# A change to a kernel

A Trainium2 kernel in raw Bass. Each change is traced through the code before it is run; then its result is given, and at the end why.

## The inputs

From the reference program:

~~~python
kernel_name = 'mk_gnn_preln_d2_gnn_r8_c8a63d'
~~~

The reference program's inputs, by name, type and shape:

~~~text
x: float32 [12500, 128]
src: int32 [400000]
dst: int32 [400000]
edge_type_8: int32 [400000]
edge_weight: float32 [400000]
L0_gnn_W1: float32 [257, 128]
L0_gnn_b1: float32 [128]
L0_gnn_W2: float32 [128, 128]
L0_gnn_b2: float32 [128]
L0_gnn_U1: float32 [256, 128]
L0_gnn_c1: float32 [128]
L0_gnn_U2: float32 [128, 128]
L0_gnn_c2: float32 [128]
L1_gnn_weight: float32 [4, 128, 128]
L1_gnn_w_comp: float32 [8, 4]
L1_gnn_root_weight: float32 [128, 128]
L1_gnn_bias: float32 [128]
~~~

## The kernel

This version passes the check below. Parts that the changes do not touch are left out, as marked.

~~~python
import concourse.bass as bass
from concourse import mybir
from contextlib import ExitStack
P = 128
GT = 4
# ... lines 6 to 13 stand in the diff
LEAD = 8
QUAD = 4
def after(eng, sem, n):
    if not (isinstance(n, int) and n <= 0):
        eng.wait_ge(sem, n)
def there(k):
    return not (isinstance(k, int) and k < 0)
def gnn(nc, x, dst, first, last, src_cols, dst_cols, next_cols, type_cols, w, W1, b1, W2, b2, U1, c1, U2, c2,
        basis, comp_t, root, bias, out, n_real):
    fp32, bf16, i32 = mybir.dt.float32, mybir.dt.bfloat16, mybir.dt.int32
    ALU, ACT, AX = mybir.AluOpType, mybir.ActivationFunctionType, mybir.AxisListType
    NP, D = x.shape
    NT = NP // P
    ET = src_cols.shape[1]
# ... lines 28 to 33 stand in the diff
    NCH = NT // CH
    CW = CH * P
    CA = 4 * P
    MP = 112
    MG = NGRP // MP
    HALF = 2 * GE
# ... lines 40 to 42 left out
    assert NT % (2 * CH) == 0 and 7 * MG * GE // 2 <= NP and NGRP % MP == 0 and D == P and ITERS >= 3 and NCH >= 8
    p_tab = nc.dram_tensor("p_tab", (NP, D), fp32).ap()
    q_tab = nc.dram_tensor("q_tab", (NP + W, D), fp32).ap()
    h2_tab = nc.dram_tensor("h2_tab", (NP, D), fp32).ap()
    marks = nc.dram_tensor("marks", (2, EP), bf16).ap()
    relc_tab = nc.dram_tensor("relc_tab", (P, ET), bf16).ap()
    p_rows = p_tab.rearrange("(t p) d -> p t d", p=P)
    q_rows = q_tab[0:NP, :].rearrange("(t p) d -> p t d", p=P)
# ... lines 51 to 54 left out
    def sem(name):
        return ctx.enter_context(nc.semaphore(name))
    def tensors(stack, tag=""):
        def sb(name, shape, dt):
            return stack.enter_context(nc.sbuf_tensor(name + tag, shape, dt))
        def ps(name, shape):
            return stack.enter_context(nc.psum_tensor(name + tag, shape, fp32))
        return sb, ps
    def row(v):
        return v.rearrange("(a n) -> a n", a=1)
    def col(v):
        return v.rearrange("(n a) -> n a", a=1)
    def flat(v):
        return v.rearrange("p a d -> p (a d)")
    def pairs(eng, step, lead=1):
# ... lines 70 to 72 left out
        with eng.Fori(lead, NCH // 2 - 1) as i:
            for u in range(2):
                step(i, u)
# ... lines 76 to 88 stand in the diff
        b16 = work[:, 2 * n:2 * n + 3 * n // 2].bitcast(bf16)
        return dI, pI, b16[:, 0:n], b16[:, n:2 * n], b16[:, 2 * n:3 * n]
    def marks_sync(sp, m, base_b):
        dI, pI, cont, lowm, relb = m
        rows = dst[0:EP].rearrange("(p e) -> p e", p=MP)
        sp.dma_start(dI[0:MP, 1:MG * GE + 1], dst[1:EP + 1].rearrange("(p e) -> p e", p=MP)).then_inc(dst_loaded, 16)
        sp.dma_start(dI[0:MP, 0:1], rows[:, 0:1], allow_slow_non_contiguous=True).then_inc(prev_loaded, 16)
        sp.dma_start(base_b[:, :], first.partition_broadcast(P)).then_inc(base_loaded, 16)
    def marks_sync_store(sp, m, wide=False):
        dI, pI, cont, lowm, relb = m
        sp.wait_ge(mark_step, 4 if wide else 3)
        sp.dma_start(marks[0, :].rearrange("(p e) -> p e", p=MP), relb[0:MP, :]).then_inc(marks_stored, 16)
        sp.dma_start(marks[1, :].rearrange("(p e) -> p e", p=MP), lowm[0:MP, :]).then_inc(marks_stored, 16)
# ... lines 102 to 110 left out
    def marks_vector(dve, m, wide=False):
        dL = m[0][0:MP, :]
        cont, lowm, relb = (v[0:MP, :] for v in m[2:5])
        dI, pI = dL[:, 1:MG * GE + 1], dL[:, 0:MG * GE]
        g3 = lambda v: v.rearrange("p (g e) -> p g e", e=GE)
        base = g3(dI)[:, :, 0:1].to_broadcast([MP, MG, GE])
        dve.wait_ge(dst_loaded, 16)
        dve.wait_ge(prev_loaded, 16)
        nc.vector.tensor_tensor(cont, dI, pI, ALU.is_equal).then_inc(mark_step, 1)
        dve.wait_ge(mark_step, 1)
        nc.vector.tensor_scalar(lowm, cont, -1.0, LOW, ALU.add, ALU.mult).then_inc(mark_step, 1)
        dve.wait_ge(shift_set, 1)
        nc.vector.scalar_tensor_tensor(out=g3(relb), in0=g3(dI), scalar=shift[0:MP, 0:1], in1=base,
                                       op0=ALU.add, op1=ALU.subtract).then_inc(mark_step, 1)
        if wide:
            dve.wait_ge(mark_step, 2)
            last = g3(dI)[:, :, GE - 1:GE].to_broadcast([MP, MG, GE])
            nc.vector.tensor_tensor(g3(cont), g3(dI), last, ALU.not_equal).then_inc(wide_step, 1)
            dve.wait_ge(wide_step, 1)
            nc.vector.tensor_scalar(cont, cont, FAR, W - 0.5, ALU.mult, ALU.add).then_inc(wide_step, 1)
# ... lines 131 to 133 left out
    def marks_vector_places(dve, m, base_b, relc):
        dcol, ncol = m[0][:, 0:ET], m[1][:, 0:ET]
        islast = m[2][:, 0:ET]
        g3 = lambda v: v.rearrange("p (g t) -> p g t", t=GT)
# ... lines 138 to 141 left out
        nc.vector.scalar_tensor_tensor(out=g3(relc), in0=g3(dcol), scalar=shift[:, 0:1],
                                       in1=base_b[:, :].unsqueeze(2).to_broadcast([P, NGRP, GT]),
                                       op0=ALU.add, op1=ALU.subtract).then_inc(cols_step, 1)
    def marks_vector_lasts(dve, m, relc, relL):
        dve.wait_ge(cols_step, 2)
        nc.vector.scalar_tensor_tensor(out=relL[:, :], in0=relc, scalar=1.0, in1=m[2][:, 0:ET],
                                       op0=ALU.add, op1=ALU.mult).then_inc(cols_step, 1)
# ... lines 149 to 151 left out
    with ctx:
        keep, _ = tensors(ctx)
        aggT = keep("aggT", [P, NP + W], fp32)
        ident = keep("ident", [P, P], fp32)
        idx0 = keep("idx0", [P, ET], i32)
        win = keep("win", [1, NGRP], i32)
        lane = keep("lane", [P, W], fp32)
# ... lines 159 to 178 left out
        relL = ekeep("relL", [P, ET], bf16)
        with ExitStack() as ph:
            sb, ps = tensors(ph)
# ... lines 182 to 212 left out
            with nc.Block() as block:
# ... lines 214 to 246 left out
                def _(act):
# ... lines 248 to 251 left out
                    def norm(k):
# ... lines 253 to 255 left out
                        for t in range(CH):
                            ins = nc.scalar.activation(hn[:, k % 2, t, :], xa[:, k * CH + t, :], ACT.Relu,
                                                       bias=nmr[:, k % 2, t:t + 1], scale=rstd[:, k % 2, t:t + 1])
# ... lines 259 to 271 left out
                def _(pe):
                    pe.wait_ge(ident_ready, 1)
                    pe.wait_ge(w1_loaded, 16)
                    def turn(k):
# ... lines 276 to 278 left out
                        for t in range(CH):
                            ins = nc.tensor.transpose(psH[:, k % 2, t * P:(t + 1) * P], hn[:, k % 2, t, :], ident[:, :])
                        ins.then_inc(h_transposed, 1)
                    def project(k):
# ... lines 283 to 285 left out
                        for t in range(CH):
                            a = k * CW + t * P
                            ins = nc.tensor.matmul(psP[:, k % 2, t * P:(t + 1) * P], hT[:, a:a + P], w1a[:, :], start=True, stop=True)
                        ins.then_inc(p_done, 1)
# ... lines 290 to 295 left out
                def _(dve):
                    nc.vector.memset(epsc[:, :], EPS).then_inc(eps_ready, 1)
                    def moments(k):
                        dve.wait_ge(x_loaded[k], 16)
                        for t in range(CH):
                            ins = nc.vector.bn_stats(stat[:, k % 2, t, :], xa[:, k * CH + t, :])
                        ins.then_inc(stats_done, 1)
                        dve.wait_ge(stats_done, k + 1)
                        for t in range(CH):
                            ins = nc.vector.bn_aggr(mv[:, k % 2, t, :], stat[:, k % 2, t, :])
                        ins.then_inc(moments_done, 1)
# ... lines 307 to 315 left out
                    def copy(k):
# ... lines 317 to 319 left out
                        nc.vector.tensor_copy(pr[:, k % 2, :], psP[:, k % 2, 0:CW]).then_inc(p_copied, 1)
# ... lines 321 to 328 left out
                    copy(NCH - 2)
                    copy(NCH - 1)
        consts_loaded = sem("consts_loaded")
# ... lines 332 to 350 stand in the diff
        w1b_loaded = sem("w1b_loaded")
        pad_zeroed = sem("pad_zeroed")
        pad_stored = sem("pad_stored")
        lasts_loaded = sem("lasts_loaded")
        q_done = sem("q_done")
        q_copied = sem("q_copied")
# ... lines 357 to 364 stand in the diff
                def _(pool):
                    pool.dma_reset()
                    for s in sems:
                        pool.sem_clear(s)
        def max_edges(tag, again, wide=False):
            WQ = W + wide
            with ExitStack() as ph:
                sb, ps = tensors(ph, tag)
# ... lines 373 to 382 stand in the diff
                w2 = sb("w2", [P, D], fp32)
                b1c = sb("b1c", [P, 1], fp32)
                b2b = sb("b2b", [P, D], fp32)
# ... lines 386 to 394 stand in the diff
                    w1b = sb("w1b", [P, D], fp32)
                    zrow = sb("zrow", [W, D], fp32)
                    relc = sb("relc", [P, ET], bf16)
# ... lines 398 to 405 stand in the diff
                        if opening:
                            sp.dma_start(w1b[:, :], W1[D:2 * D, :]).then_inc(w1b_loaded, 16)
                            marks_sync(sp, m, base_b)
                            sp.dma_start(ends[:, :], row(last)).then_inc(lasts_loaded, 16)
# ... lines 410 to 412 left out
                            sp.dma_start(q_tab[NP:NP + W, :], zrow[:, :]).then_inc(pad_stored, 16)
                        for s in range(GPI):
                            sp.dma_start(Qw[WQ:WQ + 1, s, :], W1[2 * D:2 * D + 1, :]).then_inc(w1c_loaded, 16)
                        sp.dma_start(w2[:, :], W2).then_inc(consts_loaded, 16)
                        sp.dma_start(b1c[:, :], col(b1)).then_inc(consts_loaded, 16)
                        sp.dma_start(b2b[:, :], b2.partition_broadcast(P)).then_inc(consts_loaded, 16)
                        if wide:
                            sp.dma_start(tail[:, :], row(last)).then_inc(tail_loaded, 16)
                            sp.wait_ge(tail_loaded, 16)
                        if opening:
                            for u in range(2):
# ... lines 424 to 450 stand in the diff
                    @block.gpsimd
# ... lines 452 to 468 stand in the diff
                        if opening:
                            pe.wait_ge(w1b_loaded, 16)
                            for k in range(NCH):
                                if k >= 2:
                                    pe.wait_ge(q_copied, k - 1)
                                for t in range(CH):
                                    a = k * CW + t * P
                                    ins = nc.tensor.matmul(psQ[k % 2][:, t * P:(t + 1) * P], hT[:, a:a + P], w1b[:, :],
                                                           start=True, stop=True)
# ... lines 478 to 531 stand in the diff
                            for k in range(NCH):
                                act.wait_ge(q_done, k + 1)
                                if k >= 2:
                                    act.wait_ge(q_stored[k % 2], 16 * (k // 2))
                                nc.scalar.activation(qrow[k % 2], psQ[k % 2][:, 0:CW], ACT.Copy).then_inc(q_copied, 1)
                                act.wait_ge(q_copied, k + 1)
                                act.dma_start(q_rows[:, k * CH:(k + 1) * CH, :],
                                              qrow[k % 2].rearrange("p (t d) -> p t d", t=CH)).then_inc(q_stored[k % 2], 16)
# ... lines 540 to 596 stand in the diff
                            marks_vector_lasts(dve, m, relc[:, :], relL)
                            dve.wait_ge(marks_stored, 32)
                            dve.wait_ge(lasts_loaded, 16)
                            nc.vector.tensor_tensor(ends[:, :], ends[:, :], win[:, :], ALU.subtract).then_inc(pass_step, 1)
# ... lines 601 to 605 left out
                            nc.vector.tensor_scalar(npass[0:1, 0:1], npass[0:1, 0:1], 1.0, None, ALU.add).then_inc(pass_step, 1)
                            dve.wait_ge(pass_step, 4)
# ... lines 608 to 637 stand in the diff
                sb, _ = tensors(ph, tag)
                if relL is None:
                    spare = hT
                    relL = sb("relLm", [P, ET], bf16)
                else:
                    spare = sb("spare", [P, 7 * MG * GE // 2], fp32)
                relc = sb("relcm", [P, ET], bf16)
                base_b = sb("basem", [P, NGRP], i32)
                m = marks_memory(spare[:, :])
                with nc.Block() as block:
                    @block.sync
                    def _(sp):
                        marks_sync(sp, m, base_b)
                        marks_sync_store(sp, m, wide)
# ... lines 652 to 654 left out
                    def _(dve):
                        step = 0 if wide else W
                        nc.vector.tensor_scalar(win[0:1, :], win[0:1, :], float(step), float(NP), ALU.add, ALU.min).then_inc(win_moved, 1)
                        nc.vector.tensor_scalar(shift[:, :], shift[:, :], -float(step), None, ALU.add).then_inc(shift_set, 1)
                        marks_vector(dve, m, wide)
                        marks_vector_places(dve, m, base_b, relc[:, :])
                        marks_vector_lasts(dve, m, relc[:, :], relL)
        def enter():
            for eng in (nc.sync, nc.gpsimd, nc.tensor, nc.scalar, nc.vector):
                eng.nop(nofuse=True)
        def passes():
            return nc.values_load(npass[0:1, 0:1], min_val=1, max_val=NP // W + 1)
        max_edges("", False)
        more = passes()
        with nc.If(more > 1):
            enter()
            clear(mark_sems + edge_sems)
            move_windows("_w", relL, True)
            max_edges("_w", False, True)
            with nc.Fori(1, more):
                clear(mark_sems + edge_sems)
                move_windows("_a", relL)
# ... lines 677 to 680 left out
        xa = xkeep("xa", [P, NT, D], fp32)
        with ExitStack() as ph:
            sb, ps = tensors(ph)
            u1 = sb("u1", [P, 2, D], fp32)
            u2 = sb("u2", [P, D], fp32)
            rootw = sb("rootw", [P, D], fp32)
# ... lines 687 to 727 left out
            with nc.Block() as block:
# ... lines 729 to 734 left out
                    def step(i, u):
                        k = 2 * i + u
                        sp.wait_ge(h2_rowed, k + 1)
                        sp.dma_start(h2_rows[:, bass.ds(k * CH, CH), :],
                                     hr2[:, u, :].rearrange("p (t d) -> p t d", t=CH)).then_inc(h2_stored[u], 16)
# ... lines 740 to 743 left out
                def _(pe):
                    pe.wait_ge(wts_loaded, 16 * len(loads))
                    def first_layer(k):
                        after(pe, y1_relu, k)
                        for a, n in ((0, CA), (CA, CW - CA)):
                            nc.tensor.matmul(psY[:, a:a + n], u1[:, 0, :], hT[:, bass.ds(k * CW + a, n)], start=True, stop=False)
                            ins = nc.tensor.matmul(psY[:, a:a + n], u1[:, 1, :], aggT[:, bass.ds(k * CW + a, n)], start=False, stop=True)
                        ins.then_inc(y1_done, 1)
                    def second_layer(k):
                        pe.wait_ge(y1_relu, k + 1)
                        after(pe, x1_added, k)
                        for t in range(CH):
                            ins = nc.tensor.matmul(psX[:, t * P:(t + 1) * P], y1[:, t * P:(t + 1) * P], u2[:, :],
                                                   start=True, stop=True)
                        ins.then_inc(y2_done, 1)
                    def turn(k, u):
                        pe.wait_ge(normed2, k + 1)
                        after(pe, h2_relu, k)
                        for t in range(CH):
                            ins = nc.tensor.transpose(psA[:, t * P:(t + 1) * P], hn2[:, u, t, :], ident[:, :])
                        ins.then_inc(h2_transposed, 1)
                    def root_term(k):
                        pe.wait_ge(h2_relu, k + 1)
                        after(pe, root_kept, k)
                        for a, n in ((0, CA), (CA, CW - CA)):
                            ins = nc.tensor.matmul(psR[:, a:a + n], rootw[:, :], hs2[:, a:a + n], start=True, stop=True)
                        ins.then_inc(root_done, 1)
                    def step(i, u):
                        k = 2 * i + u
                        first_layer(k)
                        if there(k - 3):
                            root_term(k - 3)
                        second_layer(k)
                        if there(k - 2):
                            turn(k - 2, u)
# ... lines 779 to 785 left out
                def _(act):
# ... lines 787 to 806 left out
                    def keep_root(k):
                        act.wait_ge(root_done, k + 1)
                        nc.scalar.activation(aggT[:, bass.ds(k * CW, CW)], psR[:, 0:CW], ACT.Identity,
                                             bias=biasc[:, 0:1]).then_inc(root_kept, 1)
                    def step(i, u):
                        k = 2 * i + u
                        update(k)
                        if there(k - 1):
                            square(k - 1, 1 - u)
                        if there(k - 3):
                            keep_root(k - 3)
                        if there(k - 1):
                            deviation(k - 1)
                        if there(k - 2):
                            relu(k - 2, u, i - 1)
# ... lines 822 to 860 left out
                    def step(i, u):
                        k = 2 * i + u
                        update(k, u)
                        if there(k - 1):
                            scale(k - 1, 1 - u)
                        variance(k)
                        if isinstance(k, int) and k == 1:
                            dve.wait_ge(x_again, 16)
# ... lines 869 to 884 left out
        def sum_edges(tag):
            with ExitStack() as ph:
                sb, ps = tensors(ph, tag)
# ... lines 888 to 900 left out
                V = sb("V", [P, NB, D], fp32)
# ... lines 902 to 907 left out
                S = sb("S", [P, 2, GT, NB, W], fp32)
                A = sb("A", [P, 2, NB, W], fp32)
# ... lines 910 to 924 left out
                        def step(i, s):
                            k = GPL * i + s
                            if s % QUAD == 0:
                                pool.wait_ge(l1_idx_ready, (GPL // QUAD) * i + s // QUAD + 1)
                                pool.nop(nofuse=True)
                            if there(k - GPL):
                                pool.wait_ge(summed, k - GPL + 1)
                                pool.nop(nofuse=True)
                            for j in range(GT):
                                pool.indirect_dma_start(G[:, s, j, :], None, h2_tab,
                                                        bass.IndirectOffsetOnAxis(ap=idxs[:, s, j:j + 1], axis=0)
                                                        ).then_inc(l1_gathered[s], 16)
# ... lines 937 to 958 left out
                        def step(i, s):
                            k = GPL * i + s
                            sums(i, s)
                            if there(k - 1):
                                bases(k - 1, (s + 1) % 2)
# ... lines 964 to 967 left out
                        def step(i, s):
                            k, b = GPL * i + s, s % 2
                            act.wait_ge(summed, k + 1)
                            if there(k - 2):
                                act.wait_ge(based, k - 1)
                            nc.scalar.activation(A[:, b, :, :].rearrange("p b w -> p (b w)"), psA[:, b, 0:NB * W],
                                                 ACT.Copy).then_inc(sums_copied, 1)
# ... lines 975 to 979 left out
                        def indices(i, s):
                            k = GPL * i + s
                            if there(k - GPL):
                                for n in range(s, s + QUAD):
                                    dve.wait_ge(l1_gathered[n], 16 * GT * i)
                            dve.nop(nofuse=True)
                            nc.vector.tensor_copy(idxs[:, s:s + QUAD, :].rearrange("p s j -> p (s j)"),
                                                  idx0[:, bass.ds(k * GT, QUAD * GT)]).then_inc(l1_idx_ready, 1)
# ... lines 988 to 1012 left out
                        def add(k, b):
                            dve.wait_ge(based, k + 1)
                            after(dve, l1_added, k)
                            dve.nop(nofuse=True)
                            r0 = dve.value_load(win[0:1, bass.ds(k, 1)], min_val=0, max_val=NP)
                            to = aggT[:, bass.ds(r0, W)]
                            nc.vector.tensor_tensor(to, psV[:, b, 0:W], to, ALU.add).then_inc(l1_added, 1)
                        for s in range(0, LEAD, QUAD):
                            indices(0, s)
                        def step(i, s):
                            k = GPL * i + s
                            if s % QUAD == 0 and not (isinstance(k, int) and k + LEAD >= NGRP):
                                indices(i + (s + LEAD) // GPL, (s + LEAD) % GPL)
                            if s % GPI == 0:
                                coefs(2 * i + s // GPI)
                            select(i, s)
                            if there(k - 2):
                                add(k - 2, s % 2)
# ... lines 1031 to 1069 left out
                    def step(i, u):
                        k = 2 * i + u
                        if there(k - 2):
                            act.wait_ge(ra_transposed, k - 1)
                        nc.scalar.activation(ra[:, u, :], aggT[:, bass.ds(k * CW, CW)], ACT.Relu).then_inc(ra_done, 1)
# ... lines 1075 to 1077 left out
                    def step(i, u):
                        k = 2 * i + u
                        pe.wait_ge(ra_done, k + 1)
                        if there(k - 2):
                            pe.wait_ge(x2_done, k - 1)
                        for t in range(CH):
                            ins = nc.tensor.transpose(psT[:, u, t * P:(t + 1) * P], ra[:, u, t * P:(t + 1) * P], ident[:, :])
                        ins.then_inc(ra_transposed, 1)
# ... lines 1086 to 1088 left out
                    def step(i, u):
                        k = 2 * i + u
                        dve.wait_ge(ra_transposed, k + 1)
                        xc = xa[:, bass.ds(k * CH, CH), :]
                        nc.vector.tensor_tensor(xc, psT[:, u, 0:CW].rearrange("p (t d) -> p t d", t=CH), xc, ALU.add).then_inc(x2_done, 1)
# ... lines 1094 to 1096 left out
                    def step(i, u):
                        k = 2 * i + u
                        sp.wait_ge(x2_done, k + 1)
                        sp.dma_start(out_rows[:, bass.ds(k * CH, CH), :], xa[:, bass.ds(k * CH, CH), :]).then_inc(out_stored, 16)
# ... lines 1101 to 1120 left out
    ins = {
        'x': np.pad(x, ((0, n_pad - n), (0, 0))), 'dst': np.pad(dst_pad, (1, 0), constant_values=-1),
        'first': dst_pad[::GE], 'last': dst_pad[GE - 1::GE], 'src_cols': columns(padded(src, 0)), 'dst_cols': columns(dst_pad),
        'next_cols': columns(np.pad(dst_pad, (0, 1), constant_values=-1)[1:]), 'type_cols': columns(padded(kind, 0)),
        'w': padded(w, 0),
        'W1': L0_gnn_W1, 'b1': L0_gnn_b1, 'W2': L0_gnn_W2, 'b2': L0_gnn_b2, 'U1': L0_gnn_U1, 'c1': L0_gnn_c1,
# ... lines 1127 to 1138 left out
~~~

## The check

Each version is built for the chip and then run in the instruction-level simulator with its race detector on. The run must end, and the outputs must be finite and agree with the reference within bounds. A version can fail by a data race, a semaphore race, a deadlock, NaN or inf, wrong values, a read of memory that it has not written, or a refusal by the build. The simulator fills memory that was never written with NaN and refuses most reads of bytes that still belong to an earlier tile.

## Change 1, to the kernel above

~~~diff
--- before.py
+++ after.py
@@ -6,8 +6,9 @@
 GE = GT * P
 GPI = 8
 TPI = GT * GPI
-AHEAD = 5
-HOT = 2
+PPI = GPI // 2
+AHEAD = 3
+HOT = 1
 LOGW = 6
 W = 1 << LOGW
 GPL = 16
@@ -28,6 +29,7 @@
     EP = ET * P
     ITERS = ET // TPI
     NGRP = ITERS * GPI
+    NPAIR = NGRP // 2
     NB, _, _ = basis.shape
     NR = comp_t.shape[1]
     CH = 7
@@ -76,13 +78,13 @@
         for u in range(2):
             step(NCH // 2 - 1, u)
     def sweep(eng, step):
-        for s in range(GPI):
-            step(0, s)
+        for q in range(PPI):
+            step(0, q)
         with eng.Fori(1, ITERS - 1) as i:
-            for s in range(GPI):
-                step(i, s)
-        for s in range(GPI):
-            step(ITERS - 1, s)
+            for q in range(PPI):
+                step(i, q)
+        for q in range(PPI):
+            step(ITERS - 1, q)
     def marks_memory(work):
         n = MG * GE
         dI, pI = work[:, 0:n + 1].bitcast(i32), work[:, n:2 * n].bitcast(i32)
@@ -332,19 +334,17 @@
         w1c_loaded = sem("w1c_loaded")
         agg_zeroed = sem("agg_zeroed")
         idx_ready = sem("idx_ready")
-        gathered = [sem(f"gathered{n}") for n in range(GPI)]
-        qwin_loaded = [sem(f"qwin_loaded{n}") for n in range(GPI)]
+        gathered = [sem(f"gathered{n}") for n in range(PPI)]
+        qwin_loaded = [sem(f"qwin_loaded{n}") for n in range(PPI)]
         places_loaded = [sem(f"places_loaded{n}") for n in range(GPI // 2)]
         masks_loaded = [sem(f"masks_loaded{n}") for n in range(GPI // 2)]
         wgt_loaded = [sem(f"wgt_loaded{n}") for n in range(GPI // 2)]
         onehot_ready = sem("onehot_ready")
-        z_done = sem("z_done")
+        fore_done = sem("fore_done")
         relu_done = sem("relu_done")
-        msg_done = sem("msg_done")
         scanned = sem("scanned")
-        back_done = sem("back_done")
+        rear_done = sem("rear_done")
         picks_ready = sem("picks_ready")
-        picked = sem("picked")
         added = sem("added")
         tail_loaded = sem("tail_loaded")
         place_ready = sem("place_ready")
@@ -357,8 +357,8 @@
         q_stored = [sem(f"q_stored{n}") for n in range(2)]
         pass_step = sem("pass_step")
         edge_sems = [tail_loaded, place_ready, consts_loaded, w1c_loaded, agg_zeroed, idx_ready, *gathered, *qwin_loaded, *places_loaded,
-                     *masks_loaded, *wgt_loaded, onehot_ready, z_done, relu_done, msg_done, scanned, back_done,
-                     picks_ready, picked, added]
+                     *masks_loaded, *wgt_loaded, onehot_ready, fore_done, relu_done, scanned, rear_done,
+                     picks_ready, added]
         def clear(sems):
             with nc.Block() as block:
                 @block.gpsimd
@@ -373,10 +373,10 @@
                 G = sb("G", [P, GPI, GT, D], fp32)
                 Qw = sb("Qw", [WQ + 1, GPI, D], fp32)
                 oh = sb("oh", [WQ + 1, GPI, GE], fp32)
-                Z = sb("Z", [P, 2, GE], fp32)
-                R = sb("R", [P, 2, GE], fp32)
-                O = sb("O", [P, 2, GE], fp32)
-                E = sb("E", [P, 2, GT, W], fp32)
+                Z = sb("Z", [P, HALF], fp32)
+                R = sb("R", [P, 2, HALF], fp32)
+                O = sb("O", [P, HALF], fp32)
+                E = sb("E", [P, 2 * GT, W], fp32)
                 pl = sb("pl", [WQ, GPI // 2, HALF], bf16)
                 mk = sb("mk", [P, GPI // 2, HALF], bf16)
                 idxs = sb("idxs", [P, GPI, GT], i32)
@@ -386,9 +386,9 @@
                 place = sb("place", [P, 1], fp32)
                 if wide:
                     tail = sb("tail", [1, NGRP], i32)
-                psZ = ps("psZ", [P, 2, GE])
-                psM = ps("psM", [P, 2, GE])
-                psB = ps("psB", [P, 2, GE])
+                psZ = ps("psZ", [P, HALF])
+                psM = ps("psM", [P, HALF])
+                psB = ps("psB", [P, HALF])
                 psE = ps("psE", [P, 2, GE])
                 opening = not again and not wide
                 if opening:
@@ -398,8 +398,8 @@
                     base_b = sb("base_b", [P, NGRP], i32)
                     ends = sb("ends", [1, NGRP], i32)
                     m = marks_memory(work[:, :])
-                    qrow = [flat(Z[:, :, :])[:, 0:CW], flat(O[:, :, :])[:, 0:CW]]
-                    psQ = [flat(psM[:, :, :]), flat(psB[:, :, :])]
+                    qrow = [Z[:, 0:CW], O[:, 0:CW]]
+                    psQ = [psM, psB]
                 with nc.Block() as block:
                     @block.sync
                     def _(sp):
@@ -424,27 +424,26 @@
                                 sp.wait_ge(q_stored[u], 16 * (NCH // 2))
                             sp.wait_ge(pad_stored, 16)
                             sp.wait_ge(marks_stored, 32)
-                        def step(i, s):
-                            k = GPI * i + s
-                            if there(k - GPI):
-                                sp.wait_ge(z_done, k - GPI + 1 + (s % 2 == 0))
+                        def step(i, q):
+                            p = PPI * i + q
+                            if there(p - PPI):
+                                sp.wait_ge(fore_done, p - PPI + 1)
                             sp.nop(nofuse=True)
-                            r0 = sp.value_load(win[0:1, bass.ds(k, 1)], min_val=0, max_val=NP)
-                            sp.dma_start(Qw[0:W, s, :], q_tab[bass.ds(r0, W), :]).then_inc(qwin_loaded[s], 16)
-                            if wide:
-                                r1 = sp.value_load(tail[0:1, bass.ds(k, 1)], min_val=0, max_val=NP)
-                                sp.dma_start(Qw[W:WQ, s, :], q_tab[bass.ds(r1, 1), :]).then_inc(qwin_loaded[s], 16)
-                            if s % 2 == 0:
-                                h = s // 2
-                                sp.dma_start(oh[WQ:WQ + 1, s:s + 2, :].rearrange("p a e -> p (a e)"),
-                                             row(w)[:, bass.ds(k * GE, HALF)]).then_inc(wgt_loaded[h], 16)
-                                if there(k - GPI):
-                                    sp.wait_ge(scanned, k - GPI + 3)
-                                    sp.nop(nofuse=True)
-                                sp.dma_start(pl[:, h, :], marks[0, bass.ds(k * GE, HALF)].partition_broadcast(WQ)
-                                             ).then_inc(places_loaded[h], 16)
-                                sp.dma_start(mk[:, h, :], marks[1, bass.ds(k * GE, HALF)].partition_broadcast(P)
-                                             ).then_inc(masks_loaded[h], 16)
+                            for u in range(2):
+                                r0 = sp.value_load(win[0:1, bass.ds(2 * p + u, 1)], min_val=0, max_val=NP)
+                                sp.dma_start(Qw[0:W, 2 * q + u, :], q_tab[bass.ds(r0, W), :]).then_inc(qwin_loaded[q], 16)
+                                if wide:
+                                    r1 = sp.value_load(tail[0:1, bass.ds(2 * p + u, 1)], min_val=0, max_val=NP)
+                                    sp.dma_start(Qw[W:WQ, 2 * q + u, :], q_tab[bass.ds(r1, 1), :]).then_inc(qwin_loaded[q], 16)
+                            sp.dma_start(oh[WQ:WQ + 1, 2 * q:2 * q + 2, :].rearrange("p a e -> p (a e)"),
+                                         row(w)[:, bass.ds(p * HALF, HALF)]).then_inc(wgt_loaded[q], 16)
+                            if there(p - PPI):
+                                sp.wait_ge(scanned, p - PPI + 2)
+                                sp.nop(nofuse=True)
+                            sp.dma_start(pl[:, q, :], marks[0, bass.ds(p * HALF, HALF)].partition_broadcast(WQ)
+                                         ).then_inc(places_loaded[q], 16)
+                            sp.dma_start(mk[:, q, :], marks[1, bass.ds(p * HALF, HALF)].partition_broadcast(P)
+                                         ).then_inc(masks_loaded[q], 16)
                         sweep(sp, step)
                         if opening:
                             marks_sync_end(sp, relc[:, :])
@@ -452,17 +451,18 @@
                     def _(pool):
                         if opening:
                             pool.memset(zrow[:, :], 0.0).then_inc(pad_zeroed, 1)
-                        def step(i, s):
-                            k = GPI * i + s
-                            pool.wait_ge(idx_ready, k + 1)
+                        def step(i, q):
+                            p = PPI * i + q
+                            pool.wait_ge(idx_ready, p + 1)
                             pool.nop(nofuse=True)
-                            if there(k - GPI):
-                                pool.wait_ge(z_done, k - GPI + 1)
+                            if there(p - PPI):
+                                pool.wait_ge(fore_done, p - PPI + 1)
                                 pool.nop(nofuse=True)
-                            for j in range(GT):
-                                pool.indirect_dma_start(G[:, s, j, :], None, p_tab,
-                                                        bass.IndirectOffsetOnAxis(ap=idxs[:, s, j:j + 1], axis=0)
-                                                        ).then_inc(gathered[s], 16)
+                            for s in range(2 * q, 2 * q + 2):
+                                for j in range(GT):
+                                    pool.indirect_dma_start(G[:, s, j, :], None, p_tab,
+                                                            bass.IndirectOffsetOnAxis(ap=idxs[:, s, j:j + 1], axis=0)
+                                                            ).then_inc(gathered[q], 16)
                         sweep(pool, step)
                     @block.tensor
                     def _(pe):
@@ -478,54 +478,64 @@
                                 ins.then_inc(q_done, 1)
                         pe.wait_ge(consts_loaded, 48)
                         pe.wait_ge(w1c_loaded, 16 * GPI)
-                        def z(i, s):
-                            k, b = GPI * i + s, s % 2
-                            if there(k - 2):
-                                pe.wait_ge(relu_done, k - 1)
-                            pe.wait_ge(gathered[s], 16 * GT * (i + 1))
-                            for j in range(GT):
-                                nc.tensor.matmul(psZ[:, b, j * P:(j + 1) * P], G[:, s, j, :], ident[:, :], is_transpose=True,
-                                                 start=j == 0, stop=False)
-                            pe.wait_ge(onehot_ready, k + 1)
-                            pe.wait_ge(wgt_loaded[s // 2], 16 * (i + 1))
-                            pe.wait_ge(qwin_loaded[s], (16 + 16 * wide) * (i + 1))
-                            nc.tensor.matmul(psZ[:, b, :], Qw[:, s, :], oh[:, s, :], start=False, stop=True).then_inc(z_done, 1)
-                        def msg(k, b):
-                            pe.wait_ge(relu_done, k + 1)
-                            if there(k - 2):
-                                pe.wait_ge(scanned, k)
-                            nc.tensor.matmul(psM[:, b, :], w2[:, :], Z[:, b, :], start=True, stop=True).then_inc(msg_done, 1)
-                        def back(k, b):
-                            pe.wait_ge(scanned, k + 2)
-                            if there(k - 2):
-                                pe.wait_ge(picks_ready, k - 1)
-                            for j in range(GT):
-                                ins = nc.tensor.transpose(psB[:, b, j * P:(j + 1) * P], R[:, b, j * P:(j + 1) * P], ident[:, :])
-                            ins.then_inc(back_done, 1)
-                        def pick(k, b):
-                            pe.wait_ge(picks_ready, k + 1)
-                            if there(k - 2):
-                                pe.wait_ge(added, k - 1)
-                            for j in range(GT):
-                                ins = nc.tensor.matmul(psE[:, b, 0:W], O[:, b, j * P:(j + 1) * P], E[:, b, j, :],
-                                                       start=j == 0, stop=j == GT - 1)
-                            ins.then_inc(picked, 1)
-                        def step(i, s):
-                            k = GPI * i + s
-                            z(i, s)
-                            if there(k - 1):
-                                msg(k - 1, (s + 1) % 2)
-                            if there(k - 2):
-                                back(k - 2, s % 2)
-                            if there(k - 3):
-                                pick(k - 3, (s + 1) % 2)
+                        def z(i, q):
+                            p = PPI * i + q
+                            if there(p - 1):
+                                pe.wait_ge(relu_done, p)
+                            pe.wait_ge(gathered[q], 16 * 2 * GT * (i + 1))
+                            for u in range(2):
+                                s, a = 2 * q + u, u * GE
+                                for j in range(GT):
+                                    nc.tensor.matmul(psZ[:, a + j * P:a + (j + 1) * P], G[:, s, j, :], ident[:, :], is_transpose=True,
+                                                     start=j == 0, stop=False)
+                                pe.wait_ge(onehot_ready, 2 * p + u + 1)
+                                if u == 0:
+                                    pe.wait_ge(wgt_loaded[q], 16 * (i + 1))
+                                    pe.wait_ge(qwin_loaded[q], 2 * (16 + 16 * wide) * (i + 1))
+                                ins = nc.tensor.matmul(psZ[:, a:a + GE], Qw[:, s, :], oh[:, s, :], start=False, stop=True)
+                            return ins
+                        def msg(p):
+                            pe.wait_ge(relu_done, p + 1)
+                            if there(p - 1):
+                                pe.wait_ge(scanned, p + 1)
+                            for a in (0, GE):
+                                ins = nc.tensor.matmul(psM[:, a:a + GE], w2[:, :], Z[:, a:a + GE], start=True, stop=True)
+                            return ins
+                        def back(p, r):
+                            pe.wait_ge(scanned, p + 2)
+                            if there(p - 1):
+                                pe.wait_ge(picks_ready, p)
+                            for j in range(2 * GT):
+                                ins = nc.tensor.transpose(psB[:, j * P:(j + 1) * P], R[:, r, j * P:(j + 1) * P], ident[:, :])
+                            return ins
+                        def pick(p):
+                            pe.wait_ge(picks_ready, p + 1)
+                            if there(p - 1):
+                                pe.wait_ge(added, 2 * p)
+                            for u in range(2):
+                                for j in range(GT):
+                                    t = u * GT + j
+                                    ins = nc.tensor.matmul(psE[:, u, 0:W], O[:, t * P:(t + 1) * P], E[:, t, :],
+                                                           start=j == 0, stop=j == GT - 1)
+                            return ins
+                        def step(i, q):
+                            p = PPI * i + q
+                            ins = z(i, q)
+                            if there(p - 1):
+                                ins = msg(p - 1)
+                            ins.then_inc(fore_done, 1)
+                            if there(p - 2):
+                                ins = back(p - 2, q % 2)
+                                if there(p - 3):
+                                    ins = pick(p - 3)
+                                ins.then_inc(rear_done, 1)
                         sweep(pe, step)
-                        msg(NGRP - 1, 1)
-                        back(NGRP - 2, 0)
-                        pick(NGRP - 3, 1)
-                        back(NGRP - 1, 1)
-                        pick(NGRP - 2, 0)
-                        pick(NGRP - 1, 1)
+                        msg(NPAIR - 1).then_inc(fore_done, 1)
+                        back(NPAIR - 2, 0)
+                        pick(NPAIR - 3).then_inc(rear_done, 1)
+                        back(NPAIR - 1, 1)
+                        pick(NPAIR - 2).then_inc(rear_done, 1)
+                        pick(NPAIR - 1).then_inc(rear_done, 1)
                     @block.scalar
                     def _(act):
                         if opening:
@@ -540,57 +550,57 @@
                             for u in range(2):
                                 act.wait_ge(q_stored[u], 16 * (NCH // 2))
                         act.wait_ge(consts_loaded, 48)
-                        def step(i, s):
-                            k, b = GPI * i + s, s % 2
-                            act.wait_ge(z_done, k + 1)
-                            if there(k - 2):
-                                act.wait_ge(msg_done, k - 1)
-                            nc.scalar.activation(Z[:, b, :], psZ[:, b, :], ACT.Relu, bias=b1c[:, 0:1]).then_inc(relu_done, 1)
+                        def step(i, q):
+                            p = PPI * i + q
+                            act.wait_ge(fore_done, p + 1)
+                            nc.scalar.activation(Z[:, :], psZ[:, :], ACT.Relu, bias=b1c[:, 0:1]).then_inc(relu_done, 1)
                         sweep(act, step)
                     @block.vector
                     def _(dve):
                         nc.vector.tensor_scalar(place[:, :], pidx[:, :], W - 0.5, None, ALU.min).then_inc(place_ready, 1)
-                        nc.vector.memset(R[:, 1, :], 0.0).then_inc(scanned, 1)
-                        def indices(i, s):
-                            k = GPI * i + s
-                            if there(k - GPI):
-                                dve.wait_ge(gathered[s], 16 * GT * i)
-                            nc.vector.tensor_copy(idxs[:, s, :], idx0[:, bass.ds(k * GT, GT)]).then_inc(idx_ready, 1)
-                        def onehot(i, s):
-                            k, b = GPI * i + s, s % 2
-                            if there(k - GPI):
-                                dve.wait_ge(z_done, k - GPI + 1)
-                            dve.wait_ge(places_loaded[s // 2], 16 * (i + 1))
-                            nc.vector.tensor_scalar(oh[0:WQ, s, :], pl[:, s // 2, b * GE:(b + 1) * GE], place[0:WQ, 0:1], None,
-                                                    ALU.is_equal).then_inc(onehot_ready, 1)
-                        def scan(i, s):
-                            k, b = GPI * i + s, s % 2
-                            dve.wait_ge(masks_loaded[s // 2], 16 * (i + 1))
-                            dve.wait_ge(msg_done, k + 1)
-                            dve.wait_ge(scanned, k + 1)
-                            if there(k - 2):
-                                dve.wait_ge(back_done, k - 1)
-                            nc.vector.tensor_tensor_scan(R[:, b, :], mk[:, s // 2, b * GE:(b + 1) * GE], psM[:, b, :],
-                                                         R[:, 1 - b, GE - 1:GE], ALU.add, ALU.max).then_inc(scanned, 1)
-                        def picks(k, b):
-                            dve.wait_ge(back_done, k + 1)
-                            if there(k - 2):
-                                dve.wait_ge(picked, k - 1)
-                            nc.vector.tensor_tensor(O[:, b, :].rearrange("p (j d) -> p j d", j=GT),
-                                                    psB[:, b, :].rearrange("p (j d) -> p j d", j=GT),
-                                                    b2b[:, :].unsqueeze(1).to_broadcast([P, GT, D]), ALU.add)
-                            nc.vector.tensor_tensor(E[:, b, :, :], lane[:, :].unsqueeze(1).to_broadcast([P, GT, W]),
-                                                    relL[:, bass.ds(k * GT, GT)].unsqueeze(2).to_broadcast([P, GT, W]),
+                        nc.vector.memset(R[:, 1, HALF - P:HALF], 0.0).then_inc(scanned, 1)
+                        def indices(i, q):
+                            p = PPI * i + q
+                            if there(p - PPI):
+                                dve.wait_ge(gathered[q], 16 * 2 * GT * i)
+                            nc.vector.tensor_copy(idxs[:, 2 * q:2 * q + 2, :].rearrange("p s j -> p (s j)"),
+                                                  idx0[:, bass.ds(p * 2 * GT, 2 * GT)]).then_inc(idx_ready, 1)
+                        def onehot(i, q):
+                            p = PPI * i + q
+                            if there(p - PPI):
+                                dve.wait_ge(fore_done, p - PPI + 1)
+                            dve.wait_ge(places_loaded[q], 16 * (i + 1))
+                            for u in range(2):
+                                nc.vector.tensor_scalar(oh[0:WQ, 2 * q + u, :], pl[:, q, u * GE:(u + 1) * GE], place[0:WQ, 0:1], None,
+                                                        ALU.is_equal).then_inc(onehot_ready, 1)
+                        def scan(i, q):
+                            p, r = PPI * i + q, q % 2
+                            dve.wait_ge(masks_loaded[q], 16 * (i + 1))
+                            dve.wait_ge(fore_done, p + 2)
+                            dve.wait_ge(scanned, p + 1)
+                            if there(p - 2):
+                                dve.wait_ge(rear_done, p - 1)
+                            nc.vector.tensor_tensor_scan(R[:, r, :], mk[:, q, :], psM[:, :],
+                                                         R[:, 1 - r, HALF - 1:HALF], ALU.add, ALU.max).then_inc(scanned, 1)
+                        def picks(p):
+                            dve.wait_ge(rear_done, p + 1)
+                            nc.vector.tensor_tensor(O[:, :].rearrange("p (j d) -> p j d", j=2 * GT),
+                                                    psB[:, :].rearrange("p (j d) -> p j d", j=2 * GT),
+                                                    b2b[:, :].unsqueeze(1).to_broadcast([P, 2 * GT, D]), ALU.add)
+                            nc.vector.tensor_tensor(E[:, :, :], lane[:, :].unsqueeze(1).to_broadcast([P, 2 * GT, W]),
+                                                    relL[:, bass.ds(p * 2 * GT, 2 * GT)].unsqueeze(2).to_broadcast([P, 2 * GT, W]),
                                                     ALU.is_equal).then_inc(picks_ready, 1)
-                        def add(k, b):
-                            dve.wait_ge(picked, k + 1)
-                            after(dve, added, k)
-                            dve.nop(nofuse=True)
-                            r0 = dve.value_load(win[0:1, bass.ds(k, 1)], min_val=0, max_val=NP)
-                            to = aggT[:, bass.ds(r0, W)]
-                            nc.vector.tensor_tensor(to, psE[:, b, 0:W], to, ALU.add).then_inc(added, 1)
-                        for s in range(AHEAD):
-                            indices(0, s)
+                        def add(p):
+                            dve.wait_ge(rear_done, p + 2)
+                            for u in range(2):
+                                k = 2 * p + u
+                                after(dve, added, k)
+                                dve.nop(nofuse=True)
+                                r0 = dve.value_load(win[0:1, bass.ds(k, 1)], min_val=0, max_val=NP)
+                                to = aggT[:, bass.ds(r0, W)]
+                                nc.vector.tensor_tensor(to, psE[:, u, 0:W], to, ALU.add).then_inc(added, 1)
+                        for q in range(AHEAD):
+                            indices(0, q)
                         if opening:
                             marks_vector(dve, m)
                             marks_vector_places(dve, m, base_b, relc[:, :])
@@ -608,30 +618,30 @@
                         if not again:
                             nc.vector.memset(aggT[:, 0:NP + W], 0.0).then_inc(agg_zeroed, 1)
                         dve.wait_ge(place_ready, 1)
-                        for s in range(HOT):
-                            onehot(0, s)
+                        for q in range(HOT):
+                            onehot(0, q)
                         dve.wait_ge(consts_loaded, 48)
                         if not again:
                             dve.wait_ge(agg_zeroed, 1)
-                        def step(i, s):
-                            k = GPI * i + s
-                            if not (isinstance(k, int) and k + HOT >= NGRP):
-                                onehot(i + (s + HOT) // GPI, (s + HOT) % GPI)
-                            if not (isinstance(k, int) and k + AHEAD >= NGRP):
-                                indices(i + (s + AHEAD) // GPI, (s + AHEAD) % GPI)
-                            if there(k - 1):
-                                scan(i - (s == 0), (s + GPI - 1) % GPI)
-                            if there(k - 2):
-                                picks(k - 2, s % 2)
-                            if there(k - 3):
-                                add(k - 3, (s + 1) % 2)
+                        def step(i, q):
+                            p = PPI * i + q
+                            if not (isinstance(p, int) and p + HOT >= NPAIR):
+                                onehot(i + (q + HOT) // PPI, (q + HOT) % PPI)
+                            if not (isinstance(p, int) and p + AHEAD >= NPAIR):
+                                indices(i + (q + AHEAD) // PPI, (q + AHEAD) % PPI)
+                            if there(p - 1):
+                                scan(i - (q == 0), (q + PPI - 1) % PPI)
+                            if there(p - 2):
+                                picks(p - 2)
+                            if there(p - 3):
+                                add(p - 3)
                         sweep(dve, step)
-                        scan(ITERS - 1, GPI - 1)
-                        picks(NGRP - 2, 0)
-                        add(NGRP - 3, 1)
-                        picks(NGRP - 1, 1)
-                        add(NGRP - 2, 0)
-                        add(NGRP - 1, 1)
+                        scan(ITERS - 1, PPI - 1)
+                        picks(NPAIR - 2)
+                        add(NPAIR - 3)
+                        picks(NPAIR - 1)
+                        add(NPAIR - 2)
+                        add(NPAIR - 1)
         win_moved = sem("win_moved")
         def move_windows(tag, relL=None, wide=False):
             with ExitStack() as ph:
~~~

### Trace

1. Hunks in order.
 - Constants: `PPI = 4`, `AHEAD` 5→3, `HOT` 2→1, now in pairs. `NPAIR = NGRP // 2` is added.
 - `sweep` walks q in 0..3.
 - Semaphores: `gathered` and `qwin_loaded` shrink to 4. `fore_done` replaces z_done/msg_done, `rear_done` replaces back_done/picked, and `edge_sems` follows.
 - Buffers: Z and O are `[P, HALF]`, R is `[P, 2, HALF]`, E is `[P, 2 * GT, W]`. psZ, psM and psB are `[P, HALF]`, psE is unchanged. `qrow` and `psQ` are re-expressed.
 - SP, Pool, PE, ACT and DVE bodies are rewritten per pair p, with new tails for PE and DVE.

2. Space. GE = 512, so HALF = 1024. Z and O stay 4 KiB per partition, E stays 2 KiB and R grows from 4 KiB to 8 KiB. The total cannot be formed because lines are left out; growth is small. PSUM: four tensors of 4 KiB make 16 KiB, eight banks, as before.

3. Opening aliases. `qrow = [Z[:, 0:CW], O[:, 0:CW]]` with CW = 896 fits in 1024. The Q matmuls write 128-column pieces that stay inside banks (0..511, 512..895). Does msg(0) overwrite psM before ACT has copied Q? msg(0) waits `relu_done` 1, and ACT reaches relu(0) after its `q_copied` waits and both `q_stored` waits. The same chain frees Z. O is written by picks(0), behind `rear_done` 1, behind back(0), behind msg(0) on PE. Ordered.

4. Semaphore values. PE step p ends its front half with `ins.then_inc(fore_done, 1)`, so fore_done = p+1 means z(p) and msg(p-1). Only the last matmul carries it; the Trainium skill's TensorE page says matmuls complete in program order, so z is covered too. rear_done first rises at p=2 (back(0), value 1); at p=3 it becomes 2 with back(1), pick(0). In general it is p-1 for back(p-2), pick(p-3). With N = NPAIR, the steps leave fore_done N and rear_done N-2. The tail gives fore N+1 (msg(N-1)), rear N-1 (back(N-2), pick(N-3)), N (back(N-1), pick(N-2)), N+1 (pick(N-1)). `scanned` is 1 after the memset and j+2 after scan(j).

5. Is single-buffered psZ/Z safe? z(p) overwrites psZ after `pe.wait_ge(relu_done, p)`, meaning relu(p-1). relu(p) waits fore_done p+1, which includes msg(p-1), the last reader of Z. msg(p) waits relu_done p+1. For p=5: z(5) needs relu 5, relu(5) needs fore 6, msg(5) needs relu 6. Each overwrite has its reader behind it.

6. psM: msg(p) waits scanned p+1, meaning scan(p-1). scan(p) waits `fore_done, p + 2`, meaning msg(p). Both directions hold, and PE never touches either psM bank during the scan.

7. R and the carry. scan(0) has r=0 and reads `R[:, 1, HALF-1:HALF]`; the memset covers columns HALF-P..HALF-1 of slot 1, which includes it, and `scanned` 1 is waited for. Are the remaining uninitialised columns of slot 1 read? back(1) reads them only after scan(1) wrote all 1024. scan(1) takes slot 0 column 1023 after scanned 2, so the same-engine read after write has its semaphore. scan(p) rewrites slot p%2 after rear_done p-1, which is back(p-2). scan(2) waits 1, exactly back(0). PPI is even, so q%2 equals p%2; tail slots 0 and 1 match the even N.

8. psB, O, E. back(p) waits scanned p+2 (scan(p)) and picks_ready p (picks(p-1) finished reading psB). picks(p) waits rear_done p+1, which holds back(p) and also pick(p-1), the last reader of O and E. The O write lacks an increment, yet VectorE is strict FIFO and the following E op carries it. pick(p) waits picks_ready p+1.

9. psE: add(p) waits rear_done p+2, equal to pick(p). pick(p) waits added 2p, so both reads of pair p-1 are done. add's overlapping windows of aggT wait `added` k before each read. At k=0 `after` skips the wait, but agg_zeroed was waited for.

10. SP refills, p=4: fore_done ≥ 1 means z(0) has read Qw and oh of slot 0. `scanned` ≥ 2 means scan(0) read mk; onehot(0) ran earlier on the FIFO DVE, so pl is free. The weight row writes oh partition WQ while onehot writes 0..WQ-1: disjoint. Counts: two window DMAs per pair give 32 per trip, 64 when wide, and z waits `2 * (16 + 16 * wide) * (i + 1)`. The full total is awaited, so mixed partial completions cannot satisfy it, and next-trip loads sit behind fore_done.

11. Gathers: eight DMAs per pair give 128; z waits 128(i+1), indices waits 128i before rewriting idxs. Pool waits idx_ready p+1 and fore_done p-3 before overwriting G. The prelude does indices 0,1,2 and step p does indices(p+3): p=1 gives indices(1,0), waiting gathered[0] ≥ 128. The last is p = N-4 giving N-1. Every pair appears once.

12. onehot: prelude pair 0, step p does p+1. onehot(4) in step 3 waits fore_done 1, freeing oh slot 0. Values 2p+1 and 2p+2 match z's waits.

13. Does a cycle exist? DVE step p needs fore p+1 (scan(p-1)) and rear p-1 (picks(p-2), add(p-3)), both PE step p. PE step p needs onehot(p), scan(p-2), picks(p-3), add(p-4), all DVE step p-1. It also needs relu(p-1), which requires fore p from PE step p-1. It descends by one step each time. SP at step p needs fore p-3 and scanned p-2, far behind; onehot(p+1) needs SP step p+1, which needs scan(p-3). Open.

14. Tails. DVE: scan(N-1) needs fore N+1 and rear N-2, present after msg(N-1) and step N-1. picks(N-2), add(N-3) need rear N-1; PE's back(N-2), pick(N-3) need scanned N, picks_ready N-2, added 2N-6, all from DVE step N-1. back(N-1) needs scanned N+1 and picks_ready N-1; pick(N-2) needs added 2N-4 from add(N-3). picks(N-1), add(N-2) need rear N. pick(N-1) needs picks_ready N and added 2N-2. add(N-1) needs N+1. It drains.

15. Operand legality. Matmuls stay at 512 columns, one bank each; `start=j == 0` clears one bank's bits and the next pieces overwrite, then Qw·oh adds. ACT and DVE now read 1024 contiguous fp32 across two banks, which the Trainium skill's advanced page permits on TRN2. The scan has one PSUM tensor input and SBUF others starting at partition 0. psB is the only PSUM input of the O op.

16. Numerics: marks order is linear by edge, so `p * HALF` equals two groups; relL, idx0 and win indices are 8p, 8p and 2p+u. A scan over 1024 carries what two scans of 512 carried. Clearing covers both new semaphores between passes.

17. Weighing: no fault emerged. The riskiest new access is picks(p) overwriting single-buffered O and E, closed by `dve.wait_ge(rear_done, p + 1)` since that value includes pick(p-1). The remaining doubt is SBUF space for R's extra 4 KiB. The forecast is a pass.

Verdict before the run: it passes the check (chance of passing: 88 in 100).

### Result

The version passed the check. It also gave the right result on a Trainium2 chip.

## Why change 1 passed

A near version failed with a data race:

~~~text
RaceCondition: Single-core race (core 0)
WRITE(idxs) without proper synchronization with prior op WRITE(idxs) which is DVE instruction #242, but this WRITE is only synchronized with DVE instructions through #239.
Prior Instruction I-2584 : DVE TensorCopy out=[dt.int32@idxs_set:[[32, 128], [1, 8]]] in=[dt.int32@idx0_set:[[3136, 128], [1, 8]]]  update:S[idx_ready]++1
Current Instruction I-2587 : DVE TensorCopy out=[dt.int32@idxs_set:[[32, 128], [1, 8]]] in=[dt.int32@idx0_set:[[3136, 128], [1, 8]]]  update:S[idx_ready]++1
~~~

From that version to this one:

~~~diff
--- before.py
+++ after.py
@@ -602,6 +602,4 @@
                         for q in range(AHEAD):
                             indices(0, q)
-                        for s in range(AHEAD):
-                            indices(0, s)
                         if opening:
                             marks_vector(dve, m)
~~~

The tightest place is single-buffered `O` and `E`. `picks(p)` overwrites both while `pick(p-1)` may still be reading them. `dve.wait_ge(rear_done, p + 1)` closes this: PE step p+2 raises `rear_done` to p+1 on its last matmul, after `back(p)` and `pick(p-1)`. The Trainium skill's TensorE page states that matmuls complete in program order.

The near version broke elsewhere, at slot reuse in `idxs`. It ran `for s in range(AHEAD): indices(0, s)` after the same loop over q. In trip 0, `if there(p - PPI)` is false, so `indices` waits for nothing. The second loop rewrote slots 0, 1 and 2 with no wait. The message names I-2584 and I-2587, three instructions apart and both writing eight columns; with `AHEAD = 3` they are likely the two calls for q = 0. The rule, from the message: two DVE writes to one place need a synchronization, and queue order alone does not count.

Here the prelude writes pairs 0 to 2 once, step 0 writes pair 3, and step 1's `indices(1, 0)` first waits for `gathered[0]` to reach 128. A repeated trip-0 call would bypass exactly that wait.

The trace in hindsight. The forecast was right. Steps 8 and 11 decided it. Step 8 ties the overwrite of `O` and `E` to `rear_done` p+1; step 11 counts every pair's `indices` call once and its rewrite behind 128 per trip, the property the near version lost. Steps 2 and 17 left SBUF space open because lines are left out; the build and run settle that doubt. Step 3 also follows the opening phase partly past left-out lines.

To carry over. When a prelude and a loop share one slot-filling helper whose wait is skipped in the first trip, count that each slot is filled once before the first waiting call, since a repeated call has nothing ordering it.
